# A change to a kernel

A Trainium2 kernel in raw Bass. Each change is traced through the code before it is run; then its result is given, and at the end why.

## The inputs

The reference program's inputs, by name, type and shape:

~~~text
r_dense_features: float32 [2048, 128]
ids: int32 [2048, 26]
tbl_0: float32 [1250, 128]
tbl_1: float32 [12500, 128]
tbl_2: float32 [1250, 128]
tbl_3: float32 [1250, 128]
tbl_4: float32 [125000, 128]
tbl_5: float32 [1250, 128]
tbl_6: float32 [1000, 128]
tbl_7: float32 [1000, 128]
tbl_8: float32 [1250, 128]
tbl_9: float32 [1000, 128]
tbl_10: float32 [12500, 128]
tbl_11: float32 [12500, 128]
tbl_12: float32 [1000, 128]
tbl_13: float32 [1250, 128]
tbl_14: float32 [1000, 128]
tbl_15: float32 [1000, 128]
tbl_16: float32 [1250, 128]
tbl_17: float32 [1000, 128]
tbl_18: float32 [1000, 128]
tbl_19: float32 [1250, 128]
tbl_20: float32 [1000, 128]
tbl_21: float32 [1000, 128]
tbl_22: float32 [12500, 128]
tbl_23: float32 [1250, 128]
tbl_24: float32 [12500, 128]
tbl_25: float32 [12500, 128]
W_top1: float32 [479, 512]
b_top1: float32 [512]
W_top2: float32 [512, 256]
b_top2: float32 [256]
W_top3: float32 [256, 1]
~~~

## The kernel

This version passes the check below. Lines that stand in the diff are not repeated here, as marked.

~~~python
import concourse.bass as bass
from concourse import mybir
from contextlib import ExitStack
BATCH = 2048
DIM = 128
TABLE_ROWS = [1250, 12500, 1250, 1250, 125000, 1250, 1000, 1000, 1250, 1000, 12500, 12500, 1000,
              1250, 1000, 1000, 1250, 1000, 1000, 1250, 1000, 1000, 12500, 1250, 12500, 12500]
N_TABLES = len(TABLE_ROWS)
FEATURES = N_TABLES + 1
HIDDEN1 = 512
HIDDEN2 = 256
TILE = 128
N_TILES = BATCH // TILE
# ... lines 14 to 20 stand in the diff
N_GATHERED = len(GATHERED_TABLES)
TABLE_ORDER = GATHERED_TABLES + ONEHOT_TABLES
SPLIT = N_GATHERED + 1
# ... lines 24 to 34 stand in the diff
CHUNK = 8
CHUNKS = GMM // CHUNK
PAIR_G = FEATURES - 1
PAIRS = FEATURES * (FEATURES - 1) // 2
PAIR_KT = -(-PAIRS // 128)
# ... lines 40 to 45 stand in the diff
        g = f
        while g < PAIR_G:
            n = min(PAIR_G - g, 128 - row % 128)
            moves.append((f, g, n, row // 128, row % 128))
            g += n
            row += n
    return moves
MOVES = pair_moves()
def w1_rows():
    place = [0] + [f + 1 for f in TABLE_ORDER]
    start = [f * (2 * FEATURES - f - 1) // 2 for f in range(FEATURES)]
    rows = []
    for i in range(FEATURES):
# ... lines 59 to 66 stand in the diff
    ALU = mybir.AluOpType
    ACT = mybir.ActivationFunctionType
    dense_v = dense.rearrange("(p t) d -> p t d", t=N_TILES)
    ids_v = ids.rearrange("(p t) f -> p (t f)", t=N_TILES)
    out_v = out.rearrange("(p t) o -> p (t o)", t=N_TILES)
    ctx = ExitStack()
    with ctx:
        def sb(name, shape, dt=fp32):
            return ctx.enter_context(nc.sbuf_tensor(name, shape, dt))
        def pb(name, shape):
            return ctx.enter_context(nc.psum_tensor(name, shape, fp32))
        def sem(name):
            return ctx.enter_context(nc.semaphore(name))
        ids_all = sb("ids_all", [128, N_TILES * N_TABLES], i32)
        ids_tile = sb("ids_tile", [128, SLOTS, N_GATHERED], i32)
        ids_cast = sb("ids_cast", [128, SLOTS, N_ONEHOT], fp32r)
# ... lines 83 to 103 stand in the diff
        ident = sb("ident", [128, 128])
        ident_r = sb("ident_r", [128, 128], fp32r)
        ps_t = [pb(f"ps_t{i}", [128, PER_BANK * TILE]) for i in range(2)]
        ps_g = [pb(f"ps_g{i}", [128, CHUNK, 128]) for i in range(2)]
        ps_m = [pb(f"ps_m{i}", [128, 512]) for i in range(2)]
        ids_loaded = sem("ids_loaded")
        ids_copied = sem("ids_copied")
        pool_passed = sem("pool_passed")
# ... lines 112 to 182 stand in the diff
        @block.gpsimd
        def _(pool):
            pool.memset(ident[:, :], 0.0).then_inc(ident_ready, 1)
            pool.wait_ge(ident_ready, 1)
            pool.affine_select(out=ident[:, :], in_=ident[:, :], compare_op=ALU.not_equal, fill=1.0,
                               base=0, pattern=[[-1, 128]], channel_multiplier=1).then_inc(ident_ready, 1)
            pool.iota(row_id_int[:, :], pattern=[[1, OH_ROWS]], base=0, channel_multiplier=OH_ROWS).then_inc(row_ids_made, 1)
            def gather(q, b, first=False):
                t = SLOTS * q + b
                if not first:
                    pool.wait_ge(transposed, T_BATCHES * (t - SLOTS + 1))
                    pool.sem_inc(pool_passed)
                pool.tensor_copy(ids_tile[:, b, :], ids_all[:, bass.ds(t * N_TABLES, N_GATHERED)]).then_inc(ids_copied, 1)
                pool.wait_ge(ids_copied, t + 1)
                pool.sem_inc(pool_passed)
                for f in range(N_GATHERED):
                    pool.indirect_dma_start(
                        out=emb[:, b, f, :], out_offset=None, in_=tables[GATHERED_TABLES[f]][:, :],
                        in_offset=bass.IndirectOffsetOnAxis(ap=ids_tile[:, b, f:f + 1], axis=0),
                    ).then_inc(gathered[b], 16)
            pool.wait_ge(ids_loaded, 16)
            for b in range(SLOTS):
                gather(0, b, first=True)
            with pool.Fori(1, GROUPS) as q:
                for b in range(SLOTS):
                    gather(q, b)
        @block.tensor
        def _(pe):
            def spread_ids(i):
                for b in range(SLOTS):
                    last = nc.tensor.matmul(ps_m[i % 2][:, b * TILE:(b + 1) * TILE],
                                            ids_cast[:, b, i:i + 1].to_broadcast([128, 128]), ident_r[:, :],
                                            start=True, stop=True)
                last.then_inc(ids_spread, 1)
            def spread_first_ids(q):
# ... lines 218 to 232 stand in the diff
                                ps_t[j % 2][:, k * GCOLS:(k + 1) * GCOLS], part[:, i, r * DIM:(r + 1) * DIM],
                                onehot[0:OH_PARTS, i % 2, r, :], start=(r == 0 and part is table_high),
                                stop=(r == OH_ROWS - 1 and part is table_low))
                    last.then_inc(onehot_used, 1)
                    if i + 2 < N_ONEHOT:
                        spread_ids(i + 2)
            def transposes(q, b):
                pe.wait_ge(gathered[b], 16 * N_GATHERED * (q + 1))
# ... lines 241 to 315 stand in the diff
                src = ids_all[:, bass.ds(q * SLOTS * N_TABLES, SLOTS * N_TABLES)].rearrange("p (b f) -> p b f", b=SLOTS)
# ... lines 317 to 428 stand in the diff
        a = inputs[name]
        if name == "ids":
            a = a[:, TABLE_ORDER]
        if name == "W_top1":
            a = a[w1_rows()]
        a = _np.ascontiguousarray(a)
# ... lines 435 to 441 stand in the diff
~~~

## The check

Each version is built for the chip and then run in the instruction-level simulator with its race detector on. The run must end, and the outputs must be finite and agree with the reference within bounds. A version can fail by a data race, a semaphore race, a deadlock, NaN or inf, wrong values, a read of memory that it has not written, or a refusal by the build. The simulator fills memory that was never written with NaN and refuses most reads of bytes that still belong to an earlier tile. The race detector takes semaphore waits and drains, with what follows from them, as order. Queue order serves between TensorE's matmuls and transposes, except in the row-tile case below; on another engine it does not order a compute instruction's write after an earlier compute instruction's read, whatever the distance. It also counts as data races, when nothing orders them, two engines on one PSUM bank and 32-partition quadrant, reads included; two matmuls from different row tiles of one tiling mode into one bank and quadrant; and two Pool instructions in which different Q7 cores both read or both write the same 16 partitions, the cores being counted from each operand's start partition. A wait on an engine's compute instruction covers its earlier compute instructions. Most reads of SBUF or PSUM bytes last written under another tensor's name are refused, padding included.

## Change 1, to the kernel above

~~~diff
--- before.py
+++ after.py
@@ -14,7 +14,7 @@
 SLOTS = 2
 GROUPS = N_TILES // SLOTS
 GCOLS = SLOTS * TILE
-N_ONEHOT = 8
+N_ONEHOT = 7
 SMALL = min(TABLE_ROWS)
 ONEHOT_TABLES = [f for f in range(N_TABLES) if TABLE_ROWS[f] == SMALL][:N_ONEHOT]
 GATHERED_TABLES = [f for f in range(N_TABLES) if f not in ONEHOT_TABLES]
@@ -24,11 +24,11 @@
 OH_ROWS = 8
 OH_PARTS = SMALL // OH_ROWS
 OH_PER_BANK = 512 // GCOLS
-OH_BANKS = N_ONEHOT // OH_PER_BANK
-STAGES = 6
+OH_BANKS = -(-N_ONEHOT // OH_PER_BANK)
 PER_BANK = 512 // TILE
 T_BATCHES = -(-SPLIT // PER_BANK)
 T_USES = OH_BANKS + SLOTS * T_BATCHES
+assert T_USES % 2 == 0
 ROWS = 32
 PACK = 128 // ROWS
 GMM = TILE // PACK
@@ -40,6 +40,10 @@
 KT1 = PAIR_KT + 1
 M1 = HIDDEN1 // 128
 M2 = HIDDEN2 // 128
+UNIT = OH_ROWS * DIM
+W1_UNITS = KT1 * HIDDEN1 // UNIT
+UNITS = N_ONEHOT + W1_UNITS + M1 * HIDDEN2 // UNIT
+STAGES = PAIR_G * GCOLS // UNIT
 def pair_moves():
     moves, row = [], 0
     for f in range(FEATURES - 1):
@@ -59,8 +63,11 @@
         for j in range(i + 1, FEATURES):
             f, g = sorted((place[i], place[j]))
             rows.append(start[f] + g - f - 1)
-    return rows + list(range(PAIRS, PAIRS + DIM))
-def build(nc, dense, ids, tables, w1, b1, w2, b2, w3, out):
+    unused = [0] * (PAIR_KT * 128 - PAIRS)
+    return rows + unused + list(range(PAIRS, PAIRS + DIM))
+def copies_before(n, bank):
+    return (n + 1 - bank) // 2
+def build(nc, dense, dense_t, ids, tables, w1, b1, w2, b2, w3, out):
     fp32 = mybir.dt.float32
     fp32r = mybir.dt.float32r
     i32 = mybir.dt.int32
@@ -83,21 +90,26 @@
         emb = sb("emb", [128, SLOTS, N_GATHERED, DIM])
         dns = sb("dns", [128, SLOTS, DIM])
         featT = sb("featT", [128, SLOTS, TILE, ROWS])
-        denseT = sb("denseT", [128, BATCH])
         gram_all = sb("gram", [128, PAIR_G * GCOLS])
         gram = gram_all[0:PAIR_G, :].rearrange("f (g n) -> f g n", g=PAIR_G)
-        stage = gram_all[0:OH_PARTS, 0:STAGES * OH_ROWS * DIM].rearrange("p (i n) -> p i n", i=STAGES)
+        stage = gram_all[:, 0:STAGES * UNIT].rearrange("p (i n) -> p i n", i=STAGES)
         table_high = sb("table_high", [OH_PARTS, N_ONEHOT, OH_ROWS * DIM], fp32r)
         table_low = sb("table_low", [OH_PARTS, N_ONEHOT, OH_ROWS * DIM], fp32r)
         row_id_int = sb("row_id_int", [128, OH_ROWS], i32)
         row_id = sb("row_id", [128, OH_ROWS])
         onehot = sb("onehot", [128, 2, OH_ROWS, GCOLS], fp32r)
-        pairsT = sb("pairsT", [128, PAIR_KT, GCOLS])
-        h1 = sb("h1", [128, M1, GCOLS])
+        x1 = sb("x1", [128, KT1, GCOLS])
+        x1_high = sb("x1_high", [128, KT1, GCOLS], fp32r)
+        x1_low = sb("x1_low", [128, KT1, GCOLS], fp32r)
+        h1 = sb("h1", [128, 2, GCOLS])
+        h1_high = sb("h1_high", [128, M1, GCOLS], fp32r)
+        h1_low = sb("h1_low", [128, M1, GCOLS], fp32r)
         h2 = sb("h2", [128, M2, GCOLS])
         y = sb("y", [128, N_TILES])
-        w1_sb = sb("w1_sb", [128, KT1, HIDDEN1])
-        w2_sb = sb("w2_sb", [128, M1, HIDDEN2])
+        w1_high = sb("w1_high", [128, KT1, HIDDEN1], fp32r)
+        w1_low = sb("w1_low", [128, KT1, HIDDEN1], fp32r)
+        w2_high = sb("w2_high", [128, M1, HIDDEN2], fp32r)
+        w2_low = sb("w2_low", [128, M1, HIDDEN2], fp32r)
         w3_sb = sb("w3_sb", [128, M2])
         b1_sb = sb("b1_sb", [128, M1])
         b2_sb = sb("b2_sb", [128, M2])
@@ -112,71 +124,94 @@
         sp_passed = sem("sp_passed")
         gathered = [sem(f"gathered{b}") for b in range(SLOTS)]
         dense_loaded = [sem(f"dense_loaded{b}") for b in range(SLOTS)]
-        weights_loaded = sem("weights_loaded")
         biases_loaded = sem("biases_loaded")
         ident_ready = sem("ident_ready")
         pads_zeroed = sem("pads_zeroed")
         row_ids_made = sem("row_ids_made")
         setup_done = sem("setup_done")
-        stage_loaded = [sem(f"stage_loaded{i}") for i in range(N_ONEHOT)]
-        high_made = sem("high_made")
-        low_made = sem("low_made")
+        unit_loaded = [sem(f"unit_loaded{i}") for i in range(UNITS)]
+        unit_high = sem("unit_high")
+        unit_low = sem("unit_low")
         ids_casted = sem("ids_casted")
         ids_spread = sem("ids_spread")
         onehot_made = sem("onehot_made")
         onehot_used = sem("onehot_used")
         transposed = sem("transposed")
-        feat_copied = sem("feat_copied")
+        bank_copied = [sem(f"bank_copied{i}") for i in range(2)]
         gram_made = sem("gram_made")
         gram_copied = sem("gram_copied")
         pairs_packed = sem("pairs_packed")
+        dense_packed = sem("dense_packed")
+        x1_high_made = sem("x1_high_made")
+        x1_low_made = sem("x1_low_made")
         h1_made = sem("h1_made")
         h1_copied = sem("h1_copied")
+        h1_low_made = sem("h1_low_made")
         h2_made = sem("h2_made")
         h2_copied = sem("h2_copied")
         y_made = sem("y_made")
         y_copied = sem("y_copied")
         out_stored = sem("out_stored")
+        def features(f, n):
+            return featT[:, :, :, f:f + n].rearrange("d b s f -> d f b s")
+        def transposed_batch(b, i):
+            n = OH_BANKS + b * T_BATCHES + i
+            k = min(PER_BANK, SPLIT - i * PER_BANK)
+            src = ps_t[n % 2][:, 0:k * TILE].rearrange("d (f s) -> d f s", f=k)
+            return n, src, features(i * PER_BANK, k)[:, :, b, :]
+        x1_tiles = [(128, 0, PAIR_KT - 1), (PAIRS - (PAIR_KT - 1) * 128, PAIR_KT - 1, PAIR_KT), (128, PAIR_KT, KT1)]
+        w1_half = KT1 // W1_UNITS
+        def unit(u):
+            if u < N_ONEHOT:
+                src = tables[ONEHOT_TABLES[u]].rearrange("(p k) d -> p k d", k=OH_ROWS)
+                return src, table_high[:, u, :], table_low[:, u, :]
+            if u < N_ONEHOT + W1_UNITS:
+                k = (u - N_ONEHOT) * w1_half
+                src = w1.rearrange("(k p) n -> p k n", p=128)[:, k:k + w1_half, :]
+                return src, w1_high[:, k:k + w1_half, :], w1_low[:, k:k + w1_half, :]
+            return w2.rearrange("(k p) n -> p k n", p=128), w2_high[:, :, :], w2_low[:, :, :]
+        def staged(u, like):
+            room = stage[0:like.shape[0], u % STAGES, :]
+            return room if len(like.shape) == 2 else room.rearrange("p (k n) -> p k n", k=like.shape[1])
         block = ctx.enter_context(nc.Block())
         @block.sync
         def _(sp):
             def load_dense(t, b):
                 sp.dma_start(dns[:, b, :], dense_v[:, bass.ds(t, 1), :]).then_inc(dense_loaded[b], 16)
-            def pack_pairs(q, first=False):
+            def pack_x1(q, first=False):
+                if not first:
+                    sp.wait_ge(x1_high_made, q)
+                    sp.sem_inc(sp_passed)
+                    sp.wait_ge(x1_low_made, q)
+                    sp.sem_inc(sp_passed)
+                sp.dma_start(x1[:, PAIR_KT, :], dense_t[:, bass.ds(q * GCOLS, GCOLS)]).then_inc(dense_packed, 16)
                 sp.wait_ge(gram_copied, SLOTS * CHUNKS * (q + 1))
                 sp.sem_inc(sp_passed)
-                if not first:
-                    sp.wait_ge(h1_made, M1 * q)
-                    sp.sem_inc(sp_passed)
                 for f, g, n, kt, row in MOVES:
-                    sp.dma_start(pairsT[row:row + n, kt, :], gram[f:f + 1, g:g + n, :]).then_inc(pairs_packed, 16)
+                    sp.dma_start(x1[row:row + n, kt, :], gram[f:f + 1, g:g + n, :]).then_inc(pairs_packed, 16)
             def next_dense(q):
                 for b in range(SLOTS):
                     sp.wait_ge(transposed, T_BATCHES * (SLOTS * q + b + 1))
                     sp.sem_inc(sp_passed)
                     load_dense(SLOTS * (q + 1) + b, b)
-            def load_table(i):
-                sp.dma_start(stage[:, i % STAGES, :], tables[ONEHOT_TABLES[i]].rearrange(
-                    "(p k) d -> p (k d)", k=OH_ROWS)).then_inc(stage_loaded[i], 16)
+            def load_unit(u):
+                src, high, _ = unit(u)
+                sp.dma_start(staged(u, src), src).then_inc(unit_loaded[u], 16)
             sp.dma_start(ids_all[:, :], ids_v).then_inc(ids_loaded, 16)
             for b in range(SLOTS):
                 load_dense(b, b)
-            for i in range(N_ONEHOT):
-                if i >= STAGES:
-                    sp.wait_ge(high_made, i - STAGES + 1)
-                    sp.wait_ge(low_made, i - STAGES + 1)
-                load_table(i)
-            for kt in range(PAIR_KT):
-                n = min(128, PAIRS - kt * 128)
-                sp.dma_start(w1_sb[0:n, kt, :], w1[kt * 128:kt * 128 + n, :]).then_inc(weights_loaded, 16)
-            sp.dma_start(w1_sb[:, PAIR_KT, :], w1[PAIRS:PAIRS + DIM, :]).then_inc(weights_loaded, 16)
-            sp.dma_start(w2_sb[:, :, :], w2.rearrange("(k p) n -> p k n", p=128)).then_inc(weights_loaded, 16)
+            for u in range(UNITS):
+                if u >= STAGES:
+                    sp.wait_ge(unit_high, u - STAGES + 1)
+                    sp.wait_ge(unit_low, u - STAGES + 1)
+                load_unit(u)
             next_dense(0)
-            pack_pairs(0, first=True)
+            sp.wait_ge(setup_done, 4)
+            pack_x1(0, first=True)
             with sp.Fori(1, GROUPS - 1) as q:
                 next_dense(q)
-                pack_pairs(q)
-            pack_pairs(GROUPS - 1)
+                pack_x1(q)
+            pack_x1(GROUPS - 1)
             sp.wait_ge(y_copied, GROUPS)
             sp.dma_start(out_v, y[:, :]).then_inc(out_stored, 16)
             sp.wait_ge(out_stored, 16)
@@ -218,15 +253,17 @@
                 pe.wait_ge(ids_casted, q + 1)
                 for i in range(2):
                     spread_ids(i)
+            def bank_free(q, n):
+                pe.wait_ge(bank_copied[n % 2], T_USES // 2 * q + n // 2)
             def onehot_products(q, first=False):
                 for i in range(N_ONEHOT):
                     j, k = i // OH_PER_BANK, i % OH_PER_BANK
                     pe.wait_ge(onehot_made, N_ONEHOT * q + i + 1)
                     if first:
-                        pe.wait_ge(high_made, i + 1)
-                        pe.wait_ge(low_made, i + 1)
+                        pe.wait_ge(unit_high, i + 1)
+                        pe.wait_ge(unit_low, i + 1)
                     if k == 0 and not (first and j < 2):
-                        pe.wait_ge(feat_copied, T_USES * q + j - 1)
+                        bank_free(q, j)
                     for r in range(OH_ROWS):
                         for part in (table_high, table_low):
                             last = nc.tensor.matmul(
@@ -241,75 +278,107 @@
                 pe.wait_ge(dense_loaded[b], 16 * (q + 1))
                 for i in range(T_BATCHES):
                     n = OH_BANKS + b * T_BATCHES + i
-                    pe.wait_ge(feat_copied, T_USES * q + n - 1)
+                    bank_free(q, n)
                     for k in range(min(PER_BANK, SPLIT - i * PER_BANK)):
                         f = i * PER_BANK + k
                         src = dns[:, b, :] if f == 0 else emb[:, b, f - 1, :]
                         last = nc.tensor.transpose(ps_t[n % 2][:, k * TILE:(k + 1) * TILE], src, ident[:, :])
                     last.then_inc(transposed, 1)
-            def gram_products(q, b, first=False):
-                pe.wait_ge(feat_copied, T_USES * q + OH_BANKS + T_BATCHES * (b + 1))
-                for c in range(CHUNKS):
-                    n = b * CHUNKS + c
-                    if not (first and n < 2):
-                        pe.wait_ge(gram_copied, SLOTS * CHUNKS * q + n - 1)
-                    for k in range(CHUNK):
-                        s = (c * CHUNK + k) * PACK
-                        last = nc.tensor.matmul(ps_g[n % 2][:, k, 0:PACK * PAIR_G], featT[:, b, s:s + PACK, :],
-                                                featT[:, b, s:s + PACK, 1:FEATURES], start=True, stop=True)
-                    last.then_inc(gram_made, 1)
+            def features_ready(q, b):
+                for bank in range(2):
+                    n = copies_before(OH_BANKS + T_BATCHES * (b + 1), bank)
+                    pe.wait_ge(bank_copied[bank], T_USES // 2 * q + n)
+            def gram_chunk(q, b, c, first=False):
+                n = b * CHUNKS + c
+                if not (first and n < 2):
+                    pe.wait_ge(gram_copied, SLOTS * CHUNKS * q + n - 1)
+                for k in range(CHUNK):
+                    s = (c * CHUNK + k) * PACK
+                    last = nc.tensor.matmul(ps_g[n % 2][:, k, 0:PACK * PAIR_G], featT[:, b, s:s + PACK, :],
+                                            featT[:, b, s:s + PACK, 1:FEATURES], start=True, stop=True)
+                last.then_inc(gram_made, 1)
+            def split_products(out, w_high, w_low, x_high, x_low, first, final):
+                nc.tensor.matmul(out, w_high, x_high, start=first, stop=False)
+                nc.tensor.matmul(out, w_high, x_low, start=False, stop=False)
+                return nc.tensor.matmul(out, w_low, x_high, start=False, stop=final)
             def layer1(q):
-                pe.wait_ge(pairs_packed, 16 * len(MOVES) * (q + 1))
+                pe.wait_ge(x1_high_made, q + 1)
+                pe.wait_ge(x1_low_made, q + 1)
                 for m in range(M1):
                     if m >= 2:
                         pe.wait_ge(h1_copied, M1 * q + m - 1)
                     for kt in range(KT1):
                         n = min(128, PAIRS - kt * 128) if kt < PAIR_KT else 128
-                        rhs = pairsT[0:n, kt, :] if kt < PAIR_KT else denseT[:, bass.ds(q * GCOLS, GCOLS)]
-                        last = nc.tensor.matmul(ps_m[m % 2][:, 0:GCOLS], w1_sb[0:n, kt, m * 128:(m + 1) * 128], rhs,
-                                                start=(kt == 0), stop=(kt == KT1 - 1))
+                        cols = slice(m * 128, (m + 1) * 128)
+                        last = split_products(ps_m[m % 2][:, 0:GCOLS], w1_high[0:n, kt, cols], w1_low[0:n, kt, cols],
+                                              x1_high[0:n, kt, :], x1_low[0:n, kt, :], kt == 0, kt == KT1 - 1)
                     last.then_inc(h1_made, 1)
-            def layers23(q):
+            def layer2(q):
+                pe.wait_ge(h1_copied, M1 * (q + 1))
+                pe.wait_ge(h1_low_made, M1 * (q + 1))
                 for m in range(M2):
-                    pe.wait_ge(h1_copied, M1 * (q + 1))
                     for kt in range(M1):
-                        last = nc.tensor.matmul(ps_m[m % 2][:, 0:GCOLS], w2_sb[:, kt, m * 128:(m + 1) * 128],
-                                                h1[:, kt, :], start=(kt == 0), stop=(kt == M1 - 1))
+                        cols = slice(m * 128, (m + 1) * 128)
+                        last = split_products(ps_m[m % 2][:, 0:GCOLS], w2_high[:, kt, cols], w2_low[:, kt, cols],
+                                              h1_high[:, kt, :], h1_low[:, kt, :], kt == 0, kt == M1 - 1)
                     last.then_inc(h2_made, 1)
+            def layer3(q):
                 pe.wait_ge(h2_copied, M2 * (q + 1))
                 for b in range(SLOTS):
                     for kt in range(M2):
-                        last = nc.tensor.matmul(ps_m[0][:, b:b + 1], h2[:, kt, b * TILE:(b + 1) * TILE],
+                        last = nc.tensor.matmul(ps_t[0][:, b:b + 1], h2[:, kt, b * TILE:(b + 1) * TILE],
                                                 w3_sb[:, kt:kt + 1], start=(kt == 0), stop=(kt == M2 - 1))
                 last.then_inc(y_made, 1)
-                pe.wait_ge(y_copied, q + 1)
+            pe.wait_ge(ident_ready, 2)
             pe.wait_ge(setup_done, 3)
             spread_first_ids(0)
             onehot_products(0, first=True)
             transposes(0, 0)
-            gram_products(0, 0, first=True)
+            features_ready(0, 0)
+            for c in range(CHUNKS):
+                gram_chunk(0, 0, c, first=True)
+            transposes(0, 1)
+            features_ready(0, 1)
+            gram_chunk(0, 1, 0)
             spread_first_ids(1)
-            transposes(0, 1)
-            gram_products(0, 1)
-            pe.wait_ge(weights_loaded, 16 * (KT1 + 1))
+            for c in range(1, CHUNKS):
+                gram_chunk(0, 1, c)
+            pe.wait_ge(unit_high, UNITS)
+            pe.wait_ge(unit_low, UNITS)
             with pe.Fori(1, GROUPS - 1) as q:
                 onehot_products(q)
                 transposes(q, 0)
-                gram_products(q, 0)
+                features_ready(q, 0)
+                for c in range(CHUNKS):
+                    gram_chunk(q, 0, c)
                 layer1(q - 1)
-                layers23(q - 1)
+                transposes(q, 1)
+                layer2(q - 1)
+                features_ready(q, 1)
+                gram_chunk(q, 1, 0)
+                layer3(q - 1)
                 spread_first_ids(q + 1)
-                transposes(q, 1)
-                gram_products(q, 1)
-            onehot_products(GROUPS - 1)
-            transposes(GROUPS - 1, 0)
-            gram_products(GROUPS - 1, 0)
-            layer1(GROUPS - 2)
-            layers23(GROUPS - 2)
-            transposes(GROUPS - 1, 1)
-            gram_products(GROUPS - 1, 1)
-            layer1(GROUPS - 1)
-            layers23(GROUPS - 1)
+                for c in range(1, CHUNKS):
+                    gram_chunk(q, 1, c)
+                pe.wait_ge(y_copied, q)
+            q = GROUPS - 1
+            onehot_products(q)
+            transposes(q, 0)
+            features_ready(q, 0)
+            for c in range(CHUNKS):
+                gram_chunk(q, 0, c)
+            layer1(q - 1)
+            transposes(q, 1)
+            layer2(q - 1)
+            features_ready(q, 1)
+            gram_chunk(q, 1, 0)
+            layer3(q - 1)
+            for c in range(1, CHUNKS):
+                gram_chunk(q, 1, c)
+            layer1(q)
+            layer2(q)
+            pe.wait_ge(y_copied, q)
+            layer3(q)
         @block.vector
         def _(dve):
             def cast_ids(q):
@@ -317,112 +386,160 @@
                 nc.vector.tensor_copy(ids_cast[:, :, :], src[:, :, N_GATHERED:N_TABLES]).then_inc(ids_casted, 1)
             def make_onehot(q, i):
                 dve.wait_ge(ids_spread, N_ONEHOT * q + i + 1)
-                if not (isinstance(q, int) and q == 0 and i < 2):
+                if i >= 2:
                     dve.wait_ge(onehot_used, N_ONEHOT * q + i - 1)
+                elif not (isinstance(q, int) and q == 0):
+                    dve.wait_ge(onehot_used, N_ONEHOT * (q - 1) + (N_ONEHOT - 1 - i) // 2 * 2 + i + 1)
                 nc.vector.tensor_tensor(
                     onehot[:, i % 2, :, :], ps_m[i % 2][:, 0:GCOLS].unsqueeze(1).to_broadcast([128, OH_ROWS, GCOLS]),
                     row_id[:, :].unsqueeze(2).to_broadcast([128, OH_ROWS, GCOLS]), ALU.is_equal).then_inc(onehot_made, 1)
-            def features(f, n):
-                return featT[:, :, :, f:f + n].rearrange("d b s f -> d f b s")
-            def copy_products(q, first=False):
-                if not first:
-                    dve.wait_ge(gram_made, SLOTS * CHUNKS * q)
-                for j in range(OH_BANKS):
-                    for i in range(OH_PER_BANK * j + 2, min(OH_PER_BANK * (j + 1) + 2, N_ONEHOT)):
-                        make_onehot(q, i)
-                    dve.wait_ge(onehot_used, N_ONEHOT * q + OH_PER_BANK * (j + 1))
-                    nc.vector.tensor_copy(
-                        features(SPLIT + OH_PER_BANK * j, OH_PER_BANK),
-                        ps_t[j % 2][:, :].rearrange("d (f b s) -> d f b s", f=OH_PER_BANK, b=SLOTS)).then_inc(feat_copied, 1)
-            def copy_transposes(q, b):
+            def copy_transposes(q, b, i):
+                n, src, dst = transposed_batch(b, i)
+                if n % 2 == 0:
+                    dve.wait_ge(transposed, SLOTS * T_BATCHES * q + b * T_BATCHES + i + 1)
+                    nc.vector.tensor_copy(dst, src).then_inc(bank_copied[0], 1)
+            def split_x1(q):
+                dve.wait_ge(x1_high_made, q + 1)
+                for p, k0, k1 in x1_tiles:
+                    last = nc.vector.tensor_sub(x1_low[0:p, k0:k1, :], x1[0:p, k0:k1, :],
+                                                x1_high[0:p, k0:k1, :].bitcast(fp32))
+                last.then_inc(x1_low_made, 1)
+            def split_h1(q, m):
+                dve.wait_ge(h1_copied, M1 * q + m + 1)
+                nc.vector.tensor_sub(h1_low[:, m, :], h1[:, m % 2, :],
+                                     h1_high[:, m, :].bitcast(fp32)).then_inc(h1_low_made, 1)
+            def group(q, mlp=True, following=True):
+                for i in range(2, N_ONEHOT):
+                    make_onehot(q, i)
+                if following:
+                    cast_ids(q + 1)
                 for i in range(T_BATCHES):
-                    n = OH_BANKS + b * T_BATCHES + i
-                    dve.wait_ge(transposed, SLOTS * T_BATCHES * q + b * T_BATCHES + i + 1)
-                    k = min(PER_BANK, SPLIT - i * PER_BANK)
-                    src = ps_t[n % 2][:, 0:k * TILE].rearrange("d (f s) -> d f s", f=k)
-                    if i == 0:
-                        nc.vector.tensor_copy(denseT[:, bass.ds(q * GCOLS + b * TILE, TILE)], src[:, 0, :])
-                    nc.vector.tensor_copy(features(i * PER_BANK, k)[:, :, b, :], src).then_inc(feat_copied, 1)
-            def first_onehots(q):
-                cast_ids(q)
-                for i in range(2):
-                    make_onehot(q, i)
+                    copy_transposes(q, 0, i)
+                if mlp:
+                    split_x1(q - 1)
+                    for m in range(M1 - 1):
+                        split_h1(q - 1, m)
+                for i in range(T_BATCHES):
+                    copy_transposes(q, 1, i)
+                    if i == 1 and mlp:
+                        split_h1(q - 1, M1 - 1)
+                if following:
+                    for i in range(2):
+                        make_onehot(q + 1, i)
             nc.vector.memset(featT[:, :, :, FEATURES:ROWS], 0.0).then_inc(setup_done, 1)
             dve.wait_ge(row_ids_made, 1)
             nc.vector.tensor_copy(row_id[:, :], row_id_int[:, :]).then_inc(setup_done, 1)
             dve.wait_ge(ident_ready, 2)
             nc.vector.tensor_copy(ident_r[:, :], ident[:, :]).then_inc(setup_done, 1)
+            nc.vector.memset(x1[:, PAIR_KT - 1, :], 0.0).then_inc(setup_done, 1)
             dve.wait_ge(ids_loaded, 16)
-            dve.wait_ge(setup_done, 3)
-            first_onehots(0)
-            for i in range(N_ONEHOT):
-                dve.wait_ge(high_made, i + 1)
-                nc.vector.tensor_sub(table_low[:, i, :], stage[:, i % STAGES, :],
-                                     table_high[:, i, :].bitcast(fp32)).then_inc(low_made, 1)
-            copy_products(0, first=True)
-            copy_transposes(0, 0)
-            first_onehots(1)
-            copy_transposes(0, 1)
+            dve.wait_ge(setup_done, 4)
+            cast_ids(0)
+            for i in range(2):
+                make_onehot(0, i)
+            for u in range(UNITS):
+                dve.wait_ge(unit_high, u + 1)
+                _, high, low = unit(u)
+                nc.vector.tensor_sub(low, staged(u, low), high.bitcast(fp32)).then_inc(unit_low, 1)
+            group(0, mlp=False)
             with dve.Fori(1, GROUPS - 1) as q:
-                copy_products(q)
-                copy_transposes(q, 0)
-                first_onehots(q + 1)
-                copy_transposes(q, 1)
-            copy_products(GROUPS - 1)
-            copy_transposes(GROUPS - 1, 0)
-            copy_transposes(GROUPS - 1, 1)
+                group(q)
+            group(GROUPS - 1, following=False)
+            split_x1(GROUPS - 1)
+            for m in range(M1):
+                split_h1(GROUPS - 1, m)
         @block.scalar
         def _(act):
             with nc.allow_non_contiguous_dma(reason="768 bias values, once"):
                 act.dma_start(b1_sb[:, :], b1.rearrange("(m p) -> p m", p=128)).then_inc(biases_loaded, 16)
                 act.dma_start(b2_sb[:, :], b2.rearrange("(m p) -> p m", p=128)).then_inc(biases_loaded, 16)
                 act.dma_start(w3_sb[:, :], w3.rearrange("(m p) o -> p (m o)", p=128)).then_inc(biases_loaded, 16)
-            for i in range(N_ONEHOT):
-                act.wait_ge(stage_loaded[i], 16)
-                nc.scalar.activation(table_high[:, i, :], stage[:, i % STAGES, :], ACT.Copy).then_inc(high_made, 1)
-            def copy_gram(q, b, first=False):
-                if b == 0 and not first:
-                    act.wait_ge(pairs_packed, 16 * len(MOVES) * q)
-                for c in range(CHUNKS):
-                    n = b * CHUNKS + c
-                    act.wait_ge(gram_made, SLOTS * CHUNKS * q + n + 1)
-                    cols = gram[:, :, b * TILE + c * CHUNK * PACK:b * TILE + (c + 1) * CHUNK * PACK]
-                    cols = cols.rearrange("f g (k s) -> f s k g", s=PACK)
-                    for s in range(PACK):
-                        last = nc.scalar.activation(
-                            cols[:, s, :, :], ps_g[n % 2][s * ROWS:s * ROWS + PAIR_G, :, s * PAIR_G:(s + 1) * PAIR_G],
-                            ACT.Copy)
-                    last.then_inc(gram_copied, 1)
-            def relu1(q):
+            for u in range(UNITS):
+                act.wait_ge(unit_loaded[u], 16)
+                _, high, _ = unit(u)
+                nc.scalar.activation(high, staged(u, high), ACT.Copy).then_inc(unit_high, 1)
+            def copy_products(q):
+                for j in range(OH_BANKS):
+                    k = min(OH_PER_BANK, N_ONEHOT - OH_PER_BANK * j)
+                    act.wait_ge(onehot_used, N_ONEHOT * q + OH_PER_BANK * j + k)
+                    nc.scalar.activation(
+                        features(SPLIT + OH_PER_BANK * j, k),
+                        ps_t[j % 2][:, 0:k * GCOLS].rearrange("d (f b s) -> d f b s", f=k, b=SLOTS),
+                        ACT.Copy).then_inc(bank_copied[j % 2], 1)
+            def copy_transposes(q, b):
+                for i in range(T_BATCHES):
+                    n, src, dst = transposed_batch(b, i)
+                    if n % 2 == 1:
+                        act.wait_ge(transposed, SLOTS * T_BATCHES * q + b * T_BATCHES + i + 1)
+                        nc.scalar.activation(dst, src, ACT.Copy).then_inc(bank_copied[1], 1)
+            def copy_gram(q, b, c):
+                n = b * CHUNKS + c
+                act.wait_ge(gram_made, SLOTS * CHUNKS * q + n + 1)
+                cols = gram[:, :, b * TILE + c * CHUNK * PACK:b * TILE + (c + 1) * CHUNK * PACK]
+                cols = cols.rearrange("f g (k s) -> f s k g", s=PACK)
+                for s in range(PACK):
+                    last = nc.scalar.activation(
+                        cols[:, s, :, :], ps_g[n % 2][s * ROWS:s * ROWS + PAIR_G, :, s * PAIR_G:(s + 1) * PAIR_G],
+                        ACT.Copy)
+                last.then_inc(gram_copied, 1)
+            def split_x1(q):
+                act.wait_ge(dense_packed, 16 * (q + 1))
+                act.wait_ge(pairs_packed, 16 * len(MOVES) * (q + 1))
+                for p, k0, k1 in x1_tiles:
+                    last = nc.scalar.activation(x1_high[0:p, k0:k1, :], x1[0:p, k0:k1, :], ACT.Copy)
+                last.then_inc(x1_high_made, 1)
+            def relu1(q, first=False):
                 for m in range(M1):
                     act.wait_ge(h1_made, M1 * q + m + 1)
-                    nc.scalar.activation(h1[:, m, :], ps_m[m % 2][:, 0:GCOLS], ACT.Relu,
+                    if not (first and m < 2):
+                        act.wait_ge(h1_low_made, M1 * q + m - 1)
+                    nc.scalar.activation(h1[:, m % 2, :], ps_m[m % 2][:, 0:GCOLS], ACT.Relu, bias=b1_sb[:, m:m + 1])
+                    nc.scalar.activation(h1_high[:, m, :], ps_m[m % 2][:, 0:GCOLS], ACT.Relu,
                                          bias=b1_sb[:, m:m + 1]).then_inc(h1_copied, 1)
             def relu2(q):
                 for m in range(M2):
                     act.wait_ge(h2_made, M2 * q + m + 1)
                     nc.scalar.activation(h2[:, m, :], ps_m[m % 2][:, 0:GCOLS], ACT.Relu,
                                          bias=b2_sb[:, m:m + 1]).then_inc(h2_copied, 1)
+            def copy_scores(q):
                 act.wait_ge(y_made, q + 1)
-                nc.scalar.activation(y[:, bass.ds(q * SLOTS, SLOTS)], ps_m[0][:, 0:SLOTS], ACT.Copy).then_inc(y_copied, 1)
-            act.wait_ge(low_made, N_ONEHOT)
-            for b in range(SLOTS):
-                copy_gram(0, b, first=True)
+                nc.scalar.activation(y[:, bass.ds(q * SLOTS, SLOTS)], ps_t[0][:, 0:SLOTS], ACT.Copy).then_inc(y_copied, 1)
+            def group(q, mlp=True, first_mlp=False):
+                copy_products(q)
+                copy_transposes(q, 0)
+                for c in range(CHUNKS):
+                    if mlp and c == 0:
+                        split_x1(q - 1)
+                    copy_gram(q, 0, c)
+                if mlp:
+                    relu1(q - 1, first=first_mlp)
+                copy_transposes(q, 1)
+                if mlp:
+                    relu2(q - 1)
+                copy_gram(q, 1, 0)
+                if mlp:
+                    copy_scores(q - 1)
+                for c in range(1, CHUNKS):
+                    copy_gram(q, 1, c)
+            act.wait_ge(unit_low, UNITS)
+            group(0, mlp=False)
             act.wait_ge(biases_loaded, 48)
-            with act.Fori(1, GROUPS) as q:
-                copy_gram(q, 0)
-                relu1(q - 1)
-                relu2(q - 1)
-                copy_gram(q, 1)
+            group(1, first_mlp=True)
+            with act.Fori(2, GROUPS) as q:
+                group(q)
+            split_x1(GROUPS - 1)
             relu1(GROUPS - 1)
             relu2(GROUPS - 1)
+            copy_scores(GROUPS - 1)
 def kernel(**inputs):
     import numpy as _np
     import concourse.bacc as _bacc
     from concourse import mybir as _mybir
     from concourse.bass_utils import run_bass_kernel_spmd as _run
     nc = _bacc.Bacc("TRN2", target_bir_lowering=False, num_devices=1)
-    names = ["r_dense_features", "ids"] + [f"tbl_{f}" for f in range(N_TABLES)]
+    by_tile = _np.asarray(inputs["r_dense_features"]).reshape(TILE, N_TILES, DIM).transpose(2, 1, 0)
+    inputs["dense_t"] = by_tile.reshape(DIM, BATCH)
+    names = ["r_dense_features", "dense_t", "ids"] + [f"tbl_{f}" for f in range(N_TABLES)]
     names += ["W_top1", "b_top1", "W_top2", "b_top2", "W_top3"]
     arrays, args = {}, {}
     for name in names:
@@ -435,7 +552,7 @@
         arrays[f"in_{name}_dram"] = a
         args[name] = nc.dram_tensor(f"in_{name}_dram", a.shape, _mybir.dt.from_np(a.dtype), kind="ExternalInput").ap()
     out = nc.dram_tensor("out_0_dram", (BATCH, 1), _mybir.dt.float32, kind="ExternalOutput").ap()
-    build(nc, args["r_dense_features"], args["ids"], [args[f"tbl_{f}"] for f in range(N_TABLES)], args["W_top1"],
+    build(nc, args["r_dense_features"], args["dense_t"], args["ids"], [args[f"tbl_{f}"] for f in range(N_TABLES)], args["W_top1"],
           args["b_top1"], args["W_top2"], args["b_top2"], args["W_top3"], out)
     r = _run(nc, [arrays], core_ids=[0])
     return r.results[0]["out_0_dram"]
~~~

### Trace

1. Diff in order.
- Constants: `N_ONEHOT` 8→7, `OH_BANKS` rounds up, `STAGES` is derived, and `UNIT`, `W1_UNITS`, `UNITS` are new.
- `w1_rows` pads to 512 rows; `copies_before` and the input `dense_t` are new.
- Buffers: `denseT`, `pairsT`, `w1_sb`, `w2_sb` go. `x1`, high/low pairs for x1, h1, w1, w2, and a two-slot `h1` come.
- Semaphores: `unit_*`, `bank_copied[2]`, `dense_packed`, `x1_*`, `h1_low_made`.
- SP: `pack_x1`, `load_unit`.
- PE: `bank_free`, `features_ready`, `gram_chunk`, three-product layers, layer 3 in `ps_t[0]`, new order.
- DVE: even-bank copies, low halves. ACT: product copies, odd-bank copies, high halves, scores.
- Host: builds `dense_t`.

2. Constants. There are nine tables of 1000 rows, so seven one-hot is possible. `N_GATHERED`=19, `SPLIT`=20, `T_BATCHES`=5, `OH_BANKS`=4, `T_USES`=14, even. `PAIRS`=351, `PAIR_KT`=3, `KT1`=4, `W1_UNITS`=2, `UNITS`=10, `STAGES`=6656//1024=6. The w1 list has 351+33+128=512 rows, which "(k p) n" with p=128 needs. Table products fill features 20..26, the last bank holding one (`k = min(2, 7-6)`). Features 27..31 are the zeroed pad.

3. Space, in bytes per partition. ids 1664+152+56; emb 19456; dns 1024; featT 32768; gram 26624; tables 57344; row ids 64; onehot 16384; x1 three times 4096; h1 2048 and its halves 8192; h2 2048; y 64; w1 16384; w2 8192; small weights 32; identities 1024. The sum is 205808. The Trainium skill's SBUF page gives about 208 KiB usable, so about 7000 remain. PSUM is unchanged: 2+4+2 banks.

4. Units. `load_unit` for u=6 waits for `unit_high` and `unit_low` ≥1, so stage 0 has been read by both ACT and DVE; u=9 waits for 4. Shapes agree: a table is [125,8,128] into a 125-partition room, w1 [128,2,512], w2 [128,4,256]. Does ACT overwrite `stage` through `gram` too early? `act.wait_ge(unit_low, UNITS)` stands first, and DVE reached 10 only after `unit_high` 10, so ACT's own reads are covered as well. Loading depends only on SP, ACT and DVE; DVE's two earlier one-hots need only PE's spread, which waits for `ids_casted` and setup. No cycle at the start.

5. `ps_t` counts. Bank 0 uses are n=0,2 (ACT) and 4,6,8,10,12 (DVE); bank 1 uses are 1,3,5,7,9,11,13 (ACT). Each is seven a group, matching `T_USES // 2`. `bank_free(q, 4)` asks 7q+2, both ACT copies; n=6 asks 7q+3. Can ACT's and DVE's increments of `bank_copied[0]` stand in for each other? DVE's n=4 copy waits for `transposed`, which PE issues only after seeing 7q+2, and ACT's j=0 of the next group waits for `onehot_used`, issued after `bank_free(q, 0)` saw 7q. Each value has one possible set behind it. `features_ready(q, 0)` asks 5 and 4 for n<9, and b=1 asks 7 and 7; both right.

6. featT reuse, since `dve.wait_ge(gram_made, ...)` is gone. ACT's `copy_products(q)` follows its `copy_gram(q-1, 1, 3)`, which waited for `gram_made` 8q. DVE's first copy waits for a `transposed` of group q, issued on PE after those gram products; the TensorE page says matmuls complete in program order. ACT and DVE write different feature columns. Ordered.

7. One-hot slots with an odd count. The wait for group q+1, i=0 is 7q+6+0+1=7q+7, the last even product (i=6). For i=1 it is 7q+4+2=7q+6, product i=5. For i=6 it is 7q+5, product i=4. `ids_cast` is rewritten after `make_onehot(q, 6)` saw `ids_spread` 7q+7. Correct.

8. `ps_m`. Layer 1 begins after PE saw all seven `onehot_made` of the group. For m=2 it waits for `h1_copied` 4q+1, raised by the second of the two ACT reads. Layer 2 waits for all four; `spread_first_ids(q + 1)` follows layer 3's wait for `h2_copied`. No two engines meet on the bank.

9. Does layer 3 in `ps_t[0]` collide? Before it, `features_ready(q, 1)` saw bank 0 at 7(q+1), so DVE has drained it. The next writer, `onehot_products`, comes after `pe.wait_ge(y_copied, q)`. In the tail, y_copied ≥7 precedes `layer3(7)`. Closed.

10. x1. The memset is the fourth `setup_done`, and SP waits for 4. Later packs wait for `x1_high_made` q and `x1_low_made` q, the two readers. ACT waits for both DMA totals, and SP cannot start the next totals before ACT has passed. ACT's `split_x1(q-1)` precedes `copy_gram(q, 0, 0)`, so the removed pairs wait before gram is overwritten survives. Rewriting `x1_high` follows ACT's earlier wait for `h1_made`; PE's layer 1 behind it had waited for DVE's `x1_low_made`. DVE rewrites `x1_low` after the new `x1_high_made`, so it inherits this. Tile 2 is read only in rows 0..94, all packed.

11. h1. ACT m=0 of MLP group q waits for `h1_low_made` 4q-1, the read of slot 0 by m=2; m=1 waits for 4q. The first call skips exactly two. `h1_high`, `h1_low` and `h2` are rewritten after ACT saw `h2_made` or `y_made` of the previous group, which cover PE's and, through `h1_low_made`, DVE's reads.

12. Deadlock in a middle group. PE: products, T(q,0), gram 0..3, layer 1, T(q,1), layer 2, gram 4, layer 3, spread, gram 5..7. ACT follows that order. Suspicion: DVE's `split_h1(3)` sits after its n=10 copy while ACT needs low halves. ACT's relu m=3 needs only low m=1, which DVE does before T(q,1); so ACT ends relu 1 and copies n=9, PE goes on to n=11, DVE copies n=10, splits m=3, copies n=12, and layer 2 starts. SP's pack of q-1 needs gram of q-1 and the split of q-2, both past. `cast_ids(q + 1)` comes early on DVE. Trips: PE and DVE 1..6 plus 7, ACT 1, then 2..7; they match, and spreads end at 7. No cycle.

13. Values and operands. `dense_t` is [d, t, p] flattened, column t·128+p, so a group's 256 columns match (b, s). PE's three products omit only low×low. Every new fp32r operand is written by an engine as fp32r; GpSimd and DMA get no PSUM operand; tensor_sub inputs all start at partition 0. `w3_sb` is covered through ACT's `biases_loaded` wait and `h2_copied`.

14. Weighing. No place stayed open. The riskiest new access is layer 3's write of `ps_t[0]`, closed by `features_ready(q, 1)` before it and `pe.wait_ge(y_copied, q)` after it. The shared `bank_copied[0]` comes next, closed by causality in step 5. The forecast is a pass.

Verdict before the run: it passes the check (chance of passing: 86 in 100).

### Result

The version passed the check.

## Why change 1 passed

A near version failed with a data race:

~~~text
RaceCondition: Single-core race (core 0)
WRITE(gram) without proper synchronization with prior op READ(gram) that updates pairs_packed to 16, but this WRITE only waited on pairs_packed >= 0. The prior op is SDMA packets on HWDGE queue of SP (qSPDynamicHW) engines 0,1,2,3,4,5,6,7,8,9,10,11,12 (#16 on engine 0).
Prior Instruction I-83 :  SP DMACopy out=[dt.float32@x1_set:[[1024, 26], [1, 1], [1, 256]]] in=[dt.float32@gram_set:[[6656, 1], [256, 26], [1, 256]]] queue=qSPDynamicHW mode=Copy oob_is_err=True cce_op=AluOpType.bypass single_packet=False ant_dge_precooked=False  update:S[pairs_packed]+=16
[cut]
~~~

From that version to this one:

~~~diff
--- before.py
+++ after.py
@@ -509,5 +509,5 @@
                 copy_transposes(q, 0)
                 for c in range(CHUNKS):
-                    if mlp and c == CHUNKS // 2:
+                    if mlp and c == 0:
                         split_x1(q - 1)
                     copy_gram(q, 0, c)
~~~

The easiest break was `gram`. Change 1 removes ACT's `if b == 0 and not first: act.wait_ge(pairs_packed, 16 * len(MOVES) * q)`, although `pack_x1` still reads `gram` by DMA while packing pairs.

The wait now sits inside `split_x1`. Its position, `if mlp and c == 0: split_x1(q - 1)`, puts `act.wait_ge(pairs_packed, 16 * len(MOVES) * (q + 1))`, called with q - 1, ahead of `copy_gram(q, 0, 0)`. So every pack DMA of the previous group has finished before ACT overwrites `gram`. In group 0, where that call is absent, `act.wait_ge(unit_low, UNITS)` protects the bytes that `stage` shares.

The near version differs only in `c == CHUNKS // 2`, which is 2, so chunks 0 and 1 were copied first. Its message reports a WRITE of `gram` that "only waited on pairs_packed >= 0" against I-83, a pack DMA reading row 0 of `gram`. The cut message does not print the writer; it is likely ACT's first copy of group 1.

The deciding rule, from the message and the DMA page, is that a wait on the DMA's completion semaphore orders the overwrite after its read.

On a chip. No chip run of this version is shown, and a pass in the simulator leaves that open.

The trace in hindsight. The forecast was right. Step 10 decided it: `split_x1(q-1)` before `copy_gram(q, 0, 0)` preserves the removed wait, exactly where the near version raced. Step 14 instead called layer 3's write of `ps_t[0]` the riskiest access; its two closing waits are sound.

Step 2 is false in "There are nine tables of 1000 rows": `TABLE_ROWS` holds ten. Taking seven remains possible, so nothing after it changes.

The other counts agree on recount, including 205808 bytes, the seven copies per bank, and the one-hot waits. The pass settles in the checker the doubts on the shared `bank_copied[0]`, the odd one-hot slots and the issue order across engines.

To carry over. When a change moves a completion wait into another helper, check that the helper is called before the first write to the buffer those DMAs read, not merely somewhere in the same group.
